# Building the causal row-maximum mask on the GpSimd engine instead of loading it from DRAM

A Trainium2 kernel in raw Bass, reviewed for correctness before it was run.

## The reference

~~~python
import numpy as np
import jax
import jax.numpy as jnp
def _softmax(x, axis=-1):
    return jax.nn.softmax(x, axis=axis)
def _gelu(x):
    return jax.nn.gelu(x, approximate=True)
def _silu(x):
    return jax.nn.silu(x)
def _sigmoid(x):
    return jax.nn.sigmoid(x)
def _layernorm(x, axis=-1, eps=1e-05):
    m = jnp.mean(x, axis=axis, keepdims=True)
    v = jnp.var(x, axis=axis, keepdims=True)
    return (x - m) / jnp.sqrt(v + eps)
def _scatter_add(tgt, idx, src, axis=0):
    return tgt.at[idx].add(src)
def _segment_sum(src, seg, n):
    return jax.ops.segment_sum(src, seg, n)
kernel_name = 'mk_sandwich_d1_jaxref_r4_3dfba7'
def setup_inputs(seed: int=0):
    np.random.seed(seed)
    _w = jnp.asarray
    def _L0_attn_setup():
        import jax, jax.numpy as jnp
        import numpy as np
        import math
        EMBED_DIM = 512
        NUM_HEADS = 16
        HEAD_DIM = EMBED_DIM // NUM_HEADS
        SCALE = 1.0 / math.sqrt(HEAD_DIM)
        _BASE = 2.0 ** (-2.0 ** (-(math.log2(NUM_HEADS) - 3)))
        ALIBI_SLOPES = np.array([_BASE ** i for i in range(1, NUM_HEADS + 1)], dtype=np.float32)
        key = jax.random.key(seed)
        ks = jax.random.split(key, 7)
        B, L, D, R_KV, R_Q = (2, 512, EMBED_DIM, 128, 384)
        std = 0.02
        return {'hidden_states': jax.random.normal(ks[0], (B, L, D), jnp.float32), 'Wq_down': jax.random.normal(ks[1], (R_Q, D), jnp.float32) * std, 'Wq_up': jax.random.normal(ks[2], (NUM_HEADS * HEAD_DIM, R_Q), jnp.float32) * std, 'Wkv_down': jax.random.normal(ks[3], (R_KV, D), jnp.float32) * std, 'k_up': jax.random.normal(ks[4], (NUM_HEADS, R_KV, HEAD_DIM), jnp.float32) * std, 'v_up': jax.random.normal(ks[5], (NUM_HEADS, R_KV, HEAD_DIM), jnp.float32) * std, 'Wo': jax.random.normal(ks[6], (D, D), jnp.float32) * std}
    _L0_attn_in = _L0_attn_setup()
    def _L0_ffn_setup():
        import jax, jax.numpy as jnp
        import numpy as np
        _FP4_LUT = jnp.array([0.0, 0.5, 1.0, 1.5, 2.0, 3.0, 4.0, 6.0, -0.0, -0.5, -1.0, -1.5, -2.0, -3.0, -4.0, -6.0], dtype=jnp.float32)
        GROUP_SIZE = 128
        EPS = 1e-06
        def _dequant_fp4(packed_i32, scales_f16, group_size):
            out_f, in_p = packed_i32.shape
            w = packed_i32.astype(jnp.uint32)
            shifts = jnp.arange(8, dtype=jnp.uint32) * 4
            nib = w[:, :, None] >> shifts & jnp.uint32(15)
            vals = _FP4_LUT[nib.astype(jnp.int32)].reshape(out_f, in_p * 8)
            s = scales_f16.astype(jnp.float32).T
            s_full = jnp.repeat(s, group_size, axis=1)
            return vals * s_full
        key = jax.random.key(seed)
        k1, k2, k3, k4, k5 = jax.random.split(key, 5)
        B, S, H, I = (4, 512, 512, 1408)
        x = jax.random.normal(k1, (B, S, H), dtype=jnp.float32)
        gate_up_packed = jax.random.randint(k2, (2 * I, H // 8), 0, 2147483647, dtype=jnp.int32)
        gate_up_scales = jax.random.uniform(k3, (H // GROUP_SIZE, 2 * I), dtype=jnp.float32).astype(jnp.float16)
        down_packed = jax.random.randint(k4, (H, I // 8), 0, 2147483647, dtype=jnp.int32)
        down_scales = jax.random.uniform(k5, (I // GROUP_SIZE, H), dtype=jnp.float32).astype(jnp.float16)
        return {'x': x, 'gate_up_packed': gate_up_packed, 'gate_up_scales': gate_up_scales, 'down_packed': down_packed, 'down_scales': down_scales}
    _L0_ffn_in = _L0_ffn_setup()
    _d = {'L0_attn_hidden_states': _L0_attn_in['hidden_states'], 'L0_attn_Wq_down': _L0_attn_in['Wq_down'], 'L0_attn_Wq_up': _L0_attn_in['Wq_up'], 'L0_attn_Wkv_down': _L0_attn_in['Wkv_down'], 'L0_attn_k_up': _L0_attn_in['k_up'], 'L0_attn_v_up': _L0_attn_in['v_up'], 'L0_attn_Wo': _L0_attn_in['Wo'], 'L0_ffn_gate_up_packed': _L0_ffn_in['gate_up_packed'], 'L0_ffn_gate_up_scales': _L0_ffn_in['gate_up_scales'], 'L0_ffn_down_packed': _L0_ffn_in['down_packed'], 'L0_ffn_down_scales': _L0_ffn_in['down_scales']}
    _x0 = _d['L0_attn_hidden_states']
    _d['L0_attn_hidden_states'] = jax.random.normal(jax.random.fold_in(jax.random.key(seed), 1), (16, 512, 512), dtype=_x0.dtype)
    del _x0
    return _d
def reference(L0_attn_hidden_states, L0_attn_Wq_down, L0_attn_Wq_up, L0_attn_Wkv_down, L0_attn_k_up, L0_attn_v_up, L0_attn_Wo, L0_ffn_gate_up_packed, L0_ffn_gate_up_scales, L0_ffn_down_packed, L0_ffn_down_scales):
    def _L0_attn_ref(hidden_states, Wq_down, Wq_up, Wkv_down, k_up, v_up, Wo):
        import jax, jax.numpy as jnp
        import numpy as np
        import math
        EMBED_DIM = 512
        NUM_HEADS = 16
        HEAD_DIM = EMBED_DIM // NUM_HEADS
        SCALE = 1.0 / math.sqrt(HEAD_DIM)
        _BASE = 2.0 ** (-2.0 ** (-(math.log2(NUM_HEADS) - 3)))
        ALIBI_SLOPES = np.array([_BASE ** i for i in range(1, NUM_HEADS + 1)], dtype=np.float32)
        B, L, D = hidden_states.shape
        q = hidden_states @ Wq_down.T @ Wq_up.T
        q = q.reshape(B, L, NUM_HEADS, HEAD_DIM).transpose(0, 2, 1, 3)
        c = hidden_states @ Wkv_down.T
        k = jnp.einsum('bsr,hrd->bhsd', c, k_up)
        v = jnp.einsum('bsr,hrd->bhsd', c, v_up)
        scores = jnp.einsum('bhqd,bhkd->bhqk', q, k) * SCALE
        pos = jnp.arange(L)
        dist = jnp.abs(pos[:, None] - pos[None, :]).astype(jnp.float32)
        slopes = jnp.asarray(ALIBI_SLOPES)
        scores = scores - slopes[None, :, None, None] * dist[None, None, :, :]
        causal = pos[:, None] >= pos[None, :]
        scores = jnp.where(causal[None, None], scores, -jnp.inf)
        attn = jax.nn.softmax(scores.astype(jnp.float32), axis=-1).astype(scores.dtype)
        out = jnp.einsum('bhqk,bhkd->bhqd', attn, v)
        out = out.transpose(0, 2, 1, 3).reshape(B, L, D)
        return out @ Wo.T
    def _L0_ffn_ref(x, gate_up_packed, gate_up_scales, down_packed, down_scales):
        import jax, jax.numpy as jnp
        import numpy as np
        _FP4_LUT = jnp.array([0.0, 0.5, 1.0, 1.5, 2.0, 3.0, 4.0, 6.0, -0.0, -0.5, -1.0, -1.5, -2.0, -3.0, -4.0, -6.0], dtype=jnp.float32)
        GROUP_SIZE = 128
        EPS = 1e-06
        def _dequant_fp4(packed_i32, scales_f16, group_size):
            out_f, in_p = packed_i32.shape
            w = packed_i32.astype(jnp.uint32)
            shifts = jnp.arange(8, dtype=jnp.uint32) * 4
            nib = w[:, :, None] >> shifts & jnp.uint32(15)
            vals = _FP4_LUT[nib.astype(jnp.int32)].reshape(out_f, in_p * 8)
            s = scales_f16.astype(jnp.float32).T
            s_full = jnp.repeat(s, group_size, axis=1)
            return vals * s_full
        I = gate_up_packed.shape[0] // 2
        w_gu = _dequant_fp4(gate_up_packed, gate_up_scales, GROUP_SIZE)
        w_down = _dequant_fp4(down_packed, down_scales, GROUP_SIZE)
        gate_up = jnp.einsum('bsh,oh->bso', x, w_gu)
        gate, up = (gate_up[..., :I], gate_up[..., I:])
        h = jax.nn.silu(gate) * up
        y = jnp.einsum('bsi,hi->bsh', h, w_down)
        rms = jnp.sqrt(jnp.mean(y * y, axis=-1, keepdims=True) + EPS)
        return y / rms
    x = L0_attn_hidden_states
    x = x + _layernorm(_L0_attn_ref(_layernorm(x, axis=-1), L0_attn_Wq_down, L0_attn_Wq_up, L0_attn_Wkv_down, L0_attn_k_up, L0_attn_v_up, L0_attn_Wo), axis=-1)
    x = x + _layernorm(_L0_ffn_ref(_layernorm(x, axis=-1), L0_ffn_gate_up_packed, L0_ffn_gate_up_scales, L0_ffn_down_packed, L0_ffn_down_scales), axis=-1)
    return x
_drawn_inputs = setup_inputs
def setup_inputs(seed=0):
    import zlib
    import numpy as np
    out = dict(_drawn_inputs(seed))
    spreads = {}
    factors = {'L0_attn_Wq_down': 4.225, 'L0_attn_Wq_up': 4.171, 'L0_attn_k_up': 4.197}
    for name, (base, spread) in spreads.items():
        noise = np.random.default_rng([zlib.crc32(name.encode()), seed]).standard_normal(out[name].shape)
        drawn = base * np.exp(spread * noise) if base else spread * noise
        out[name] = jnp.asarray(drawn.astype(out[name].dtype))
    for name, factor in factors.items():
        out[name] = (out[name] * factor).astype(out[name].dtype)
    return out
~~~

## The kernel before

This version passed the check below.

Parts that the change does not touch are left out, as marked.

~~~python
from contextlib import ExitStack
import concourse.bass as bass
import numpy as np
from concourse import mybir
B, L, D = 16, 512, 512
H, HD = 16, 32
RQ, RKV = 384, 128
I = 1408
P = 128
NT = L // P
KC = D // P
HG = P // HD
NG = H // HG
MI = I // P
GROUPS = D // P
UNITS = 2 * MI + MI
S_X, S_W, S_WQ, S_W4 = 2.0 ** 4, 2.0 ** 8, 2.0 ** 6, 2.0 ** 6
S_C, S_QK, S_V, S_H = 2.0 ** 4, 2.0 ** 4, 2.0 ** 6, 2.0 ** -8
S_SCORE = S_QK * S_QK
ROW_MAX = 1024.0
FP8_SCALE = 2.0 ** 6
EPS, RMS_EPS = 1e-5, 1e-6
COUNTS = {
    "dense": (0, 18, 52, 52), "free": (0, 18, 52, 52), "hi": (0, 13, 17, 17),
    "mx": (0, 64, 64, 64), "mxfree": (0, 64, 64, 64), "mh": (0, 1, 1, 1), "mrow": (0, 16, 16, 16),
    "st": (0, 64, 64, 64), "exp": (0, 64, 64, 64), "pv": (0, 4, 4, 4), "on": (0, 4, 4, 4),
    "oh": (0, 4, 4, 4), "ol": (0, 4, 4, 4), "stk": (0, 384, 384, 384), "xin": (16, 16, 16, 0),
    "xres": (64, 0, 64, 64), "ln1": (4, 4, 4, 0), "ve": (1, 1, 7, 6), "rs": (1, 1, 7, 6),
    "z2": (0, 0, 4, 4), "add2": (0, 0, 4, 4), "ln3": (0, 0, 4, 4),
    "po": (0, 0, 4, 4), "out0": (16, 0, 32, 32), "out1": (16, 0, 32, 32), "tanh": (0, 0, 11, 11), "hh": (0, 0, 11, 11),
    "hl": (0, 0, 11, 11), "chain": (8, 12, 44, 36),
}
ATT_JOBS = {"P1": 0, "C": 4, "Q": 5, "K": 9, "V": 13, "MT": 17}
BOTH_JOBS = {"P1": 0, "WO": 4, "C": 8, "Q": 9, "K": 13, "V": 17, "X2": 21, "F": 25, "MT": 35, "G": 36, "D": 48}
FFN_JOBS = {"WO": 0, "X2": 4, "F": 8, "D": 30}
F_EARLY = 5
def layer_program(nc, x, wq_down, wq_up_t, wkv_down_t, k_up_t, v_up_t, wo_t, gu_packed, gu_scales,
                  dn_packed, dn_scales, aug_q, aug_k, mask_max, tri, eye32, eye16, eye_big, out):
    f32, f16, bf16 = mybir.dt.float32, mybir.dt.float16, mybir.dt.bfloat16
    i32, fp8 = mybir.dt.int32, mybir.dt.float8e4
    ACT, ALU = mybir.ActivationFunctionType, mybir.AluOpType
    ctx = ExitStack()
    with ctx:
        def sb(name, shape, dt):
            return ctx.enter_context(nc.sbuf_tensor(name, shape, dt))
        wq = sb("wq", [P, 2, KC, D], f16)
        wkv = sb("wkv", [P, 2, KC, RKV], f16)
        kup = sb("kup", [P, 2, D], f16)
        vup = sb("vup", [P, 2, D], f16)
        wo = sb("wo", [P, 2, KC, D], f16)
        wgu = sb("wgu", [P, 2, KC, 2 * I], f16)
        wdn = sb("wdn", [P, 2, MI, D], f16)
        xin = sb("xin", [P, NT, D], f32)
        x1 = sb("x1", [P, NT, D], f32)
        stage = sb("stage", [P, 2, D], f32)
        tb = sb("tb", [P, 2, L], f32)
        rec = sb("rec", [P, L], f32)
        ct = sb("ct", [P, 2, L], f16)
        qst = sb("qst", [P, H, L], f16)
# ... lines 60 to 74 left out
        GUW, DNW = 2 * MI * (D // 8), KC * (I // 8)
        W = GUW + DNW
# ... lines 77 to 91 left out
        sc32 = sb("sc32", [P, 2 * MI * GROUPS + KC * MI], f32)
        mmax = sb("mmax", [P, L], bf16)
        tri_sb = sb("tri_sb", [P, P], f16)
        id32 = sb("id32", [P, P], f32)
        id16 = sb("id16", [P, P], f16)
        idbig = sb("idbig", [P, P], f16)
        ones = sb("ones", [P, HD], f32)
        mcol = sb("mcol", [P, H * NT], f32)
        mh = sb("mh", [P, H * NT], f16)
        mrow = sb("mrow", [H * NT, P], f16)
        half = sb("half", [P, NT], f32)
        st6 = {n: sb("st6_" + n, [P, NT, 6], f32) for n in ("ln1", "ln2", "ln3", "lo")}
        mv = {n: sb("mv_" + n, [P, NT, 2], f32) for n in ("ln1", "ln2", "ln3", "lo")}
        ve = {n: sb("ve_" + n, [P, NT], f32) for n in ("ln1", "ln2", "ln3", "lo")}
        rs = {n: sb("rs_" + n, [P, NT], f32) for n in ("ln1", "ln2", "ln3", "lo")}
        def ps(name):
            return ctx.enter_context(nc.psum_tensor(name, [P, 512], f32))
        dense = [ps(f"dense{i}") for i in range(4)]
        score = [ps(f"score{i}") for i in range(2)]
        psO, psSum = ps("psO"), ps("psSum")
        sem = {n: ctx.enter_context(nc.semaphore("s_" + n)) for n in COUNTS}
        s_w = ctx.enter_context(nc.semaphore("s_w"))
        s_w4 = ctx.enter_context(nc.semaphore("s_w4"))
        s_const = ctx.enter_context(nc.semaphore("s_const"))
        s_aug = ctx.enter_context(nc.semaphore("s_aug"))
        s_passed_v = ctx.enter_context(nc.semaphore("s_passed_v"))
        s_passed_t = ctx.enter_context(nc.semaphore("s_passed_t"))
        s_ones = ctx.enter_context(nc.semaphore("s_ones"))
        s_half = ctx.enter_context(nc.semaphore("s_half"))
        s_bits = ctx.enter_context(nc.semaphore("s_bits"))
        s_prep_mm = ctx.enter_context(nc.semaphore("s_prep_mm"))
        s_prep_hi = ctx.enter_context(nc.semaphore("s_prep_hi"))
        s_prep_lo = ctx.enter_context(nc.semaphore("s_prep_lo"))
        s_raw_hi = ctx.enter_context(nc.semaphore("s_raw_hi"))
        s_raw_lo = ctx.enter_context(nc.semaphore("s_raw_lo"))
        s_blk_a = ctx.enter_context(nc.semaphore("s_blk_a"))
        s_blk_v = ctx.enter_context(nc.semaphore("s_blk_v"))
        def val(name, t, k):
            pre, n0, nb, n_last = COUNTS[name]
            if isinstance(t, int) and t == 0:
                return pre + k
            if isinstance(t, int) and t == B:
                return pre + n0 + nb * (B - 2) + n_last + k
            return nb * t + (pre + n0 - nb + k)
        def jobs(t):
            if isinstance(t, int) and t == 0:
                return ATT_JOBS
            return FFN_JOBS if isinstance(t, int) and t == B else BOTH_JOBS
        def job_f(t, m, up):
            j = jobs(t)
            if "G" in j and m >= F_EARLY:
                return j["G"] + 2 * (m - F_EARLY) + up
            return j["F"] + 2 * m + up
        def bank(t, n):
            pre, n0, nb, n_last = COUNTS["dense"]
            start = 0 if isinstance(t, int) and t == 0 else n0
            return (start + n) % 4
        def terms(w, a, n):
            out_ = []
            for c in range(n):
                out_ += [(w(0, c), a(0, c)), (w(0, c), a(1, c)), (w(1, c), a(0, c))]
            return out_
        def block_of(u, g):
            if u < 2 * MI:
                w0, k = (D // 8) * u + 16 * g, GROUPS * u + g
            else:
                m = u - 2 * MI
                w0, k = GUW + (I // 8) * g + 16 * m, 2 * MI * GROUPS + MI * g + m
            return codes8[:, :, 4 * w0:4 * w0 + 64], k
        def unit_dst(u, s):
            if u < 2 * MI:
                return wgu[:, s, :, P * u:P * u + P]
            return wdn[:, s, u - 2 * MI, :].rearrange("p (a b) -> p a b", a=4)
        block = ctx.enter_context(nc.Block())
        @block.tensor
        def _(pe):
            def open_job(t, n):
                if isinstance(t, int) and t == 0 and n < 4:
                    return
                pe.wait_ge(sem["free"], val("free", t, n - 3))
            def products(dst, tt, first=True, last=True):
                for k, (w, a) in enumerate(tt):
                    ins = nc.tensor.matmul(dst, w, a, start=first and k == 0, stop=last and k == len(tt) - 1)
                return ins
            def transposes(t, n, src):
                for i in range(NT):
                    ins = nc.tensor.transpose(dense[bank(t, n)][:, P * i:P * i + P], src(i), id32[:, :])
                ins.then_inc(sem["dense"], 1)
            def prepare():
                pe.wait_ge(s_const, 80)
                pe.wait_ge(s_w, 96)
                for c in range(KC):
                    for r in range(3):
                        ins = nc.tensor.matmul(dense[c][:, :], raw_wqd[:, r, P * c:P * c + P], raw_wqu[:, r, :],
                                               start=r == 0, stop=r == 2)
                    ins.then_inc(s_prep_mm, 1)
                for u in range(UNITS):
                    pe.wait_ge(s_prep_lo, u + 1)
                    pe.wait_ge(s_blk_v if u % 2 else s_blk_a, 4 * (u // 2) + 4)
                    for g in range(4):
                        ins = nc.tensor.transpose(dense[u % 4][:, P * g:P * g + P], wblk[:, u % 4, g, :], id32[:, :])
                    ins.then_inc(s_prep_mm, 1)
                pe.wait_ge(s_prep_lo, KC + UNITS)
                pe.wait_ge(s_raw_lo, 4)
            def step(t, att, ffn, nxt):
                j = jobs(t)
                if att:
                    pe.wait_ge(sem["ln1"], val("ln1", t, 0) if not (isinstance(t, int) and t == 0) else 4)
                    for c in range(KC):
                        open_job(t, j["P1"] + c)
                        transposes(t, j["P1"] + c, lambda i: xin[:, i, P * c:P * c + P])
                if ffn:
                    pe.wait_ge(sem["ol"], val("ol", t, 0))
                    for i in range(NT):
                        open_job(t, j["WO"] + i)
# ... lines 207 to 209 left out
                if att:
                    pe.wait_ge(sem["free"], val("free", t, j["P1"] + 4))
                    open_job(t, j["C"])
                    products(dense[bank(t, j["C"])][:, :],
                             terms(lambda s, c: wkv[:, s, c, :], lambda s, c: xt[:, s, c, :], KC)
                             ).then_inc(sem["dense"], 1)
                    for g in range(NG):
                        open_job(t, j["Q"] + g)
                        products(dense[bank(t, j["Q"] + g)][:, :],
                                 terms(lambda s, c: wq[:, s, c, P * g:P * g + P], lambda s, c: xt[:, s, c, :], KC)
                                 ).then_inc(sem["dense"], 1)
                    pe.wait_ge(sem["free"], val("free", t, j["C"] + 1))
                    for g in range(NG):
                        open_job(t, j["K"] + g)
# ... lines 224 to 231 left out
                if ffn:
                    pe.wait_ge(sem["ln3"], val("ln3", t, 4))
                    for c in range(KC):
                        open_job(t, j["X2"] + c)
                        transposes(t, j["X2"] + c, lambda i: xn2[:, i, P * c:P * c + P])
                    pe.wait_ge(sem["free"], val("free", t, j["X2"] + 4))
                def ffn_up(m, up, a, b):
                    n = job_f(t, m, up)
# ... lines 240 to 246 left out
                def ffn_down(i, part):
# ... lines 248 to 250 left out
                    tt = terms(lambda s, m: ht[:, s, m, P * i:P * i + P], lambda s, m: wdn[:, s, m, :], MI)
                    pe.wait_ge(sem["hl"], val("hl", t, 6 if part == 0 else MI))
                    ins = products(dense[bank(t, n)][:, :], tt[:18] if part == 0 else tt[18:], part == 0, part == 1)
                    if part == 1:
                        ins.then_inc(sem["dense"], 1)
                if not att:
# ... lines 257 to 259 left out
                    for i in range(NT):
                        ffn_down(i, 0)
                        ffn_down(i, 1)
                    return
                if isinstance(t, int) and t == 0:
                    pe.wait_ge(s_aug, 32)
                pe.wait_ge(sem["stk"], val("stk", t, 384))
                for h in range(H):
                    for i in range(NT):
                        k = NT * h + i
                        if k >= 2:
                            pe.wait_ge(sem["mxfree"], val("mxfree", t, k - 1))
                        nc.tensor.matmul(score[k % 2][:, 0:P * (i + 1)], qst[0:P - 1, h, P * i:P * i + P],
                                         kst[0:P - 1, h, 0:P * (i + 1)], start=True, stop=True).then_inc(sem["mx"], 1)
                        slot = 2 * h + i // 2
                        if ffn and i % 2 == 1 and slot < 6 * F_EARLY:
                            part = slot % 3
                            ffn_up(slot // 6, slot % 6 // 3, 4 * part, 4 * part + 4)
                pe.wait_ge(sem["mh"], val("mh", t, 1))
                open_job(t, j["MT"])
                pe.sem_inc(s_passed_t, 1)
                nc.tensor.transpose(dense[bank(t, j["MT"])][0:H * NT, 0:P // 2].bitcast(f16), mh[:, :],
                                    id16[:, :]).then_inc(sem["dense"], 1)
                if ffn:
                    ffn_up(F_EARLY, 0, 0, 12)
                    ffn_up(F_EARLY, 1, 0, 12)
                pe.wait_ge(sem["mrow"], val("mrow", t, 16))
                def filler(s, part):
                    if not ffn:
                        return
                    if s < 10:
                        ffn_up(F_EARLY + 1 + s // 2, s % 2, 6 * part, 6 * part + 6)
                    elif part == 0:
                        ffn_down((s - 10) // 2, (s - 10) % 2)
                for s in range(NG * NT):
                    g, kt = s // NT, s % NT
                    wide = L - P * kt
                    for a in range(HG):
                        h, e = HG * g + a, HG * s + a
                        if e >= 2:
                            pe.wait_ge(sem["exp"], val("exp", t, e - 1))
                        nc.tensor.matmul(score[e % 2][:, 0:wide], kst[:, h, P * kt:P * kt + P],
                                         qst[:, h, P * kt:L], start=True, stop=False)
                        nc.tensor.matmul(score[e % 2][:, 0:P], idbig[:, :], tri_sb[:, :],
                                         start=False, stop=True).then_inc(sem["st"], 1)
                        if a % 2 == 1:
                            filler(s, a // 2)
                    pe.wait_ge(sem["exp"], val("exp", t, HG * s + HG))
                    if kt == 0 and g > 0:
                        pe.wait_ge(sem["on"], val("on", t, g))
                    for a in range(HG):
                        nc.tensor.matmul(psO[HD * a:HD * a + HD, P * kt:L], v[:, kt, HD * (HG * g + a):HD * (HG * g + a) + HD],
# ... lines 312 to 321 left out
            step(0, True, False, True)
            with pe.Fori(1, B - 1) as t:
                step(t, True, True, True)
            step(B - 1, True, True, False)
            step(B, False, True, False)
        @block.scalar
        def _(act):
            def prepare():
                act.wait_ge(s_w, 96)
                for n, (dst, src) in enumerate(((kup[:, 0, :], raw_kup), (vup[:, 0, :], raw_vup),
                                                (wkv[:, 0, :, :], raw_wkv), (wo[:, 0, :, :], raw_wo))):
                    nc.scalar.activation(dst, src, ACT.Copy, scale=S_W).then_inc(s_raw_hi, 1)
                def dequantise(u):
                    act.wait_ge(s_bits, 7)
                    if u >= 4:
                        act.wait_ge(s_prep_mm, KC + u - 3)
                    for g in range(4):
                        src, k = block_of(u, g)
                        nc.scalar.activation(wblk[:, u % 4, g, :].rearrange("p (j e) -> p e j", e=2), src, ACT.Copy,
                                             scale=sc32[:, k:k + 1]).then_inc(s_blk_a, 1)
                def high(n, dst, src, scale):
                    act.wait_ge(s_prep_mm, n + 1)
                    nc.scalar.activation(dst, src, ACT.Copy, scale=scale).then_inc(s_prep_hi, 1)
                for c in range(KC):
                    high(c, wq[:, 0, c, :], dense[c][:, :], S_WQ)
                dequantise(0)
                for u in range(UNITS):
                    if u % 2 == 1 and u + 1 < UNITS:
                        dequantise(u + 1)
                    high(KC + u, unit_dst(u, 0), dense[u % 4][:, :].rearrange("p (a b) -> p a b", a=4), 1.0)
            def step(t, att, ffn, nxt):
                j = jobs(t)
                hi = [0]
                def high(n, dst, scale):
                    act.wait_ge(sem["dense"], val("dense", t, n + 1))
                    nc.scalar.activation(dst, dense[bank(t, n)][:, :], ACT.Copy, scale=scale).then_inc(sem["hi"], 1)
                def tanh(m):
                    if m >= 2:
# ... lines 360 to 412 left out
        def _(dve):
# ... lines 414 to 419 left out
            def linked(t):
                dve.wait_ge(sem["chain"], chain[0] if t is None else val("chain", t, chain[0]))
            def moments(t, name, src, tiles):
                for i in tiles:
                    link(t, nc.vector.bn_stats(st6[name][:, i, :], src(i)))
                linked(t)
                apart()
                for i in tiles:
                    link(t, nc.vector.bn_aggr(mv[name][:, i, :], st6[name][:, i, :]))
                linked(t)
            def normalise(name, dst, src, i):
                return nc.vector.tensor_scalar(dst, src, mv[name][:, i, 0:1], rs[name][:, i:i + 1],
                                               ALU.subtract, ALU.mult)
            def prepare():
# ... lines 434 to 444 left out
                bits(ts(bits1, packed, 0x70707070, 2, ALU.bitwise_and, ALU.logical_shift_right))
                bits(ts(bits2, packed, -0x7F7F7F80, None, ALU.bitwise_and))
                dve.wait_ge(s_bits, 5)
                bits(nc.vector.tensor_tensor(codes[:, 1, :], bits1, bits2, ALU.bitwise_or))
                bits(ts(sc32[:, :], sc16[:, :], FP8_SCALE * S_W4, None, ALU.mult))
                dve.wait_ge(s_bits, 7)
                def low(n, dst, src, scale, hi):
                    dve.wait_ge(s_prep_hi, n + 1)
                    nc.vector.scalar_tensor_tensor(dst, src, scale, hi, ALU.mult, ALU.subtract).then_inc(s_prep_lo, 1)
                def dequantise(u):
                    if u >= 4:
                        dve.wait_ge(s_prep_mm, KC + u - 3)
                    for g in range(4):
                        src, k = block_of(u, g)
                        nc.vector.tensor_scalar(wblk[:, u % 4, g, :].rearrange("p (j e) -> p e j", e=2), src,
                                                sc32[:, k:k + 1], None, ALU.mult).then_inc(s_blk_v, 1)
                for c in range(KC):
                    low(c, wq[:, 1, c, :], dense[c][:, :], S_WQ, wq[:, 0, c, :])
                for n, (dst, src, hi) in enumerate(((kup[:, 1, :], raw_kup, kup[:, 0, :]),
                                                    (vup[:, 1, :], raw_vup, vup[:, 0, :]),
                                                    (wkv[:, 1, :, :].rearrange("p a b -> p (a b)"), kf[:, 0:D],
# ... lines 466 to 468 left out
                    dve.wait_ge(s_raw_hi, n + 1)
                    nc.vector.scalar_tensor_tensor(dst, src, S_W, hi, ALU.mult, ALU.subtract).then_inc(s_raw_lo, 1)
                dequantise(1)
                for u in range(UNITS):
                    if u % 2 == 0 and u + 3 < UNITS:
                        dequantise(u + 3)
                    low(KC + u, unit_dst(u, 1), dense[u % 4][:, :].rearrange("p (a b) -> p a b", a=4), 1.0,
                        unit_dst(u, 0))
                dve.wait_ge(sem["xin"], 16)
                moments(None, "ln1", lambda i: xin[:, i, :], range(NT))
                nc.vector.tensor_scalar(ve["ln1"][:, :], mv["ln1"][:, :, 1], EPS, None, ALU.add).then_inc(sem["ve"], 1)
                dve.wait_ge(sem["rs"], 1)
                for i in range(NT):
                    normalise("ln1", xin[:, i, :], xin[:, i, :], i).then_inc(sem["ln1"], 1)
            def step(t, att, ffn, nxt):
# ... lines 484 to 486 left out
                his = {"P1": 0, "C": 4, "Q": 5, "K": 9, "X2": 13 if att else 0}
                def low(kind, i, dst, scale, hi):
                    n = j[kind] + i
                    dve.wait_ge(sem["dense"], val("dense", t, n + 1))
                    dve.wait_ge(sem["hi"], val("hi", t, his[kind] + i + 1))
                    nc.vector.scalar_tensor_tensor(dst, dense[bank(t, n)][:, :], scale, hi, ALU.mult,
                                                   ALU.subtract).then_inc(sem["free"], 1)
                def ask_rstd(name):
                    n_ve[0] += 1
                    scale = {"ln1": 1.0, "ln2": (S_V * S_W) ** 2, "ln3": 1.0}[name]
                    nc.vector.tensor_scalar(ve[name][:, :], mv[name][:, :, 1], EPS * scale, None,
                                            ALU.add).then_inc(sem["ve"], 1)
                def gate(m):
# ... lines 500 to 564 left out
                if att:
                    for i in range(NT):
                        n = j["V"] + i
                        dve.wait_ge(sem["dense"], val("dense", t, n + 1))
                        nc.vector.tensor_scalar(v[:, i, :], dense[bank(t, n)][:, :], S_V / (S_C * S_W), None,
                                                ALU.mult).then_inc(sem["free"], 1)
                if ffn:
                    dve.wait_ge(sem["rs"], val("rs", t, 2))
                    for i in range(NT):
                        normalise("ln3", xn2[:, i, :], x1[:, i, :], i).then_inc(sem["ln3"], 1)
                    n_ve[0] = 2
                    for c in range(KC):
                        low("X2", c, x2t[:, 1, c, :], S_X, x2t[:, 0, c, :])
                if not att:
                    for m in range(MI):
                        gate(m)
                        up(m)
                        h_low(m)
                    for i in range(NT):
                        out_tile(i)
                    return
                for h in range(H):
                    for i in range(NT):
                        k = NT * h + i
                        dve.wait_ge(sem["mx"], val("mx", t, k + 1))
                        apart()
                        wide = P * (i + 1)
                        nc.vector.tensor_tensor_reduce(out=score[k % 2][:, 0:wide], in0=score[k % 2][:, 0:wide],
                                                       in1=mmax[:, L - wide:L], scale=1.0, scalar=-3e38,
                                                       op0=ALU.add, op1=ALU.max,
                                                       accum_out=mcol[:, k:k + 1]).then_inc(sem["mxfree"], 1)
                    if ffn and h % 3 == 2 and h // 3 < F_EARLY:
                        gate(h // 3)
                    if ffn and h % 3 == 0 and h > 0:
                        up(h // 3 - 1)
                    if ffn and h % 3 == 1 and h > 1:
                        h_low((h - 4) // 3)
                dve.wait_ge(sem["mxfree"], val("mxfree", t, H * NT))
                nc.vector.tensor_scalar(mh[:, :], mcol[:, :], -1.0 / ROW_MAX, None, ALU.mult).then_inc(sem["mh"], 1)
                n = j["MT"]
                dve.wait_ge(sem["dense"], val("dense", t, n + 1))
                nc.vector.tensor_copy(mrow[:, :], dense[bank(t, n)][0:H * NT, 0:P // 2].bitcast(f16)
                                      ).then_inc(sem["free"], 1)
# ... lines 608 to 611 left out
                for s in range(NG * NT):
                    if s % NT == 0 and s > 0:
                        o_norm(s // NT - 1)
                    if ffn and s % 2 == 1 and 3 <= s <= 11:
                        h_low(F_EARLY + 1 + (s - 3) // 2)
                    if ffn and s == 0:
                        h_low(F_EARLY)
                    if ffn and s % 2 == 1 and s <= 9:
                        gate(F_EARLY + 1 + (s - 1) // 2)
                    if ffn and s % 2 == 0 and 2 <= s <= 10:
                        up(F_EARLY + 1 + (s - 2) // 2)
                    if s % NT == 1 and s > 1:
                        o_low(s // NT - 1)
                    if nxt and s == 3:
                        dve.wait_ge(sem["xin"], val("xin", t, 16))
                        moments(t, "ln1", lambda i: xin[:, i, :], range(NT))
                        ask_rstd("ln1")
                    if nxt and s == 5:
                        dve.wait_ge(sem["rs"], val("rs", t, n_ve[0]))
                        for i in range(NT):
                            normalise("ln1", xin[:, i, :], xin[:, i, :], i).then_inc(sem["ln1"], 1)
                    if ffn and s in (12, 14):
                        out_tile((s - 12) // 2)
                o_norm(NG - 1)
# ... lines 636 to 645 left out
            step(B, False, True, False)
        @block.gpsimd
        def _(pool):
            def power(t, name, k, i0=0, i1=NT):
                pool.wait_ge(sem["ve"], k if t is None else val("ve", t, k))
                nc.gpsimd.tensor_tensor(rs[name][:, i0:i1], ve[name][:, i0:i1], half[:, 0:i1 - i0],
                                        ALU.pow).then_inc(sem["rs"], 1)
            def step(t, att, ffn, nxt):
                k = 0
                if ffn:
                    power(t, "ln2", 1)
                    pool.wait_ge(sem["xres"], val("xres", t, 0))
                    for i in range(NT):
                        pool.wait_ge(sem["z2"], val("z2", t, i + 1))
                        nc.gpsimd.tensor_tensor(x1[:, i, :], x1[:, i, :], z[:, i, :], ALU.add).then_inc(sem["add2"], 1)
                    power(t, "ln3", 2)
                    k = 2
                if nxt:
                    power(t, "ln1", k + 1)
                    k += 1
                if ffn:
                    for i in range(NT):
                        power(t, "lo", k + i + 1, i, i + 1)
                        pool.wait_ge(sem["free"], val("free", t, jobs(t)["D"] + i + 1))
                        nc.gpsimd.tensor_tensor(stage[:, i % 2, :], stage[:, i % 2, :], x1[:, i, :],
                                                ALU.add).then_inc(sem["po"], 1)
            pool.wait_ge(s_half, 1)
            power(None, "ln1", 1)
            step(0, True, False, True)
            with pool.Fori(1, B - 1) as t:
                step(t, True, True, True)
            step(B - 1, True, True, False)
            step(B, False, True, False)
        @block.sync
        def _(sp):
            rows = lambda a: a.rearrange("(i p) d -> p i d", p=P)
            def step(t, att, ffn, nxt):
                j = jobs(t)
                if nxt:
                    sp.wait_ge(sem["dense"], val("dense", t, j["P1"] + 4))
                    sp.dma_start(xin[:, :, :], rows(x[t + 1, :, :])).then_inc(sem["xin"], 16)
                if att:
                    for last, hi, dst, slots in ((j["Q"] + 4, 0, qst, (0, 1, 0)), (j["K"] + 4, 2, kst, (0, 0, 1))):
                        sp.wait_ge(sem["free"], val("free", t, last))
                        for slot, s in enumerate(slots):
                            for a in range(HG):
                                sp.dma_start(
                                    dst[HD * slot:HD * slot + HD, :, :].rearrange("p (g a) l -> p g a l", a=HG)[:, :, a, :],
                                    qk[HD * a:HD * a + HD, hi + s, :, :]).then_inc(sem["stk"], 16)
                    sp.wait_ge(sem["free"], val("free", t, j["MT"] + 1))
                    sp.dma_start(qst[P - 1:P, :, :].rearrange("p h (i q) -> p (h i) q", q=P),
                                 mrow[:, :]).then_inc(sem["mrow"], 16)
                if ffn:
                    for i in range(NT):
                        sp.wait_ge(sem["po"], val("po", t, i + 1))
                        sp.dma_start(out[t - 1, P * i:P * i + P, :], stage[:, i % 2, :]).then_inc(sem[f"out{i % 2}"], 16)
                        if att:
                            sp.dma_start(x1[:, i, :], x[t, P * i:P * i + P, :]).then_inc(sem["xres"], 16)
            sp.sem_inc(sem["out0"], 16)
            sp.sem_inc(sem["out1"], 16)
            sp.dma_start(raw_wqd, wq_down.rearrange("(r p) d -> p r d", p=P)).then_inc(s_w, 16)
            sp.dma_start(raw_wqu, wq_up_t.rearrange("(r p) d -> p r d", p=P)).then_inc(s_w, 16)
            sp.dma_start(qf[:, 6 * D:8 * D].rearrange("p (a b) -> p a b", a=2)[:, 0, :], k_up_t).then_inc(s_w, 16)
            sp.dma_start(qf[:, 6 * D:8 * D].rearrange("p (a b) -> p a b", a=2)[:, 1, :], v_up_t).then_inc(s_w, 16)
            sp.dma_start(raw_wkv, wkv_down_t.rearrange("(r p) d -> p r d", p=P)).then_inc(s_w, 16)
            sp.dma_start(raw_wo, wo_t.rearrange("(r p) d -> p r d", p=P)).then_inc(s_w, 16)
            for k, (dst, src) in enumerate((
                    (packed[:, 0:GUW].rearrange("p (u w) -> p u w", w=D // 8), gu_packed.rearrange("(u p) w -> p u w", p=P)),
                    (packed[:, GUW:W].rearrange("p (u w) -> p u w", w=I // 8), dn_packed.rearrange("(u p) w -> p u w", p=P)),
                    (sc16[:, 0:2 * MI * GROUPS].rearrange("p (u g) -> p u g", g=GROUPS), gu_scales.rearrange("(u p) g -> p u g", p=P)),
                    (sc16[:, 2 * MI * GROUPS:].rearrange("p (u g) -> p u g", g=MI), dn_scales.rearrange("(u p) g -> p u g", p=P)))):
                sp.dma_start(dst, src).then_inc(s_w4, 16)
            for dst, src in ((mmax, mask_max), (tri_sb, tri), (id32, eye32), (id16, eye16), (idbig, eye_big)):
                sp.dma_start(dst[:, :], src).then_inc(s_const, 16)
            sp.dma_start(xin[:, :, :], rows(x[0, :, :])).then_inc(sem["xin"], 16)
            for i in range(NT):
                sp.dma_start(x1[:, i, :], x[0, P * i:P * i + P, :]).then_inc(sem["xres"], 16)
            sp.wait_ge(s_prep_lo, KC)
            sp.wait_ge(s_raw_lo, 4)
            sp.dma_start(qst[96:P - 1, :, :], aug_q[0:HD - 1, :, :]).then_inc(s_aug, 16)
            sp.dma_start(kst[96:P, :, :], aug_k).then_inc(s_aug, 16)
            step(0, True, False, True)
            with sp.Fori(1, B - 1) as t:
                step(t, True, True, True)
            step(B - 1, True, True, False)
            step(B, False, True, False)
            sp.wait_ge(sem["out0"], 16 + 32 * B)
            sp.wait_ge(sem["out1"], 16 + 32 * B)
def constants():
    import ml_dtypes
    slopes = np.array([(2.0 ** (-2.0 ** (-(np.log2(H) - 3)))) ** i for i in range(1, H + 1)], np.float32)
    aug_q = np.zeros((HD, H, L), np.float16)
    aug_k = np.zeros((HD, H, L), np.float16)
    pos = np.arange(L, dtype=np.float16)
    left = slopes.astype(np.float64) * S_SCORE
    for n in range(3):
        part = left.astype(np.float16)
        left = left - part
        aug_q[2 * n] = part[:, None]
        aug_k[2 * n] = pos[None]
        aug_q[2 * n + 1] = -pos[None]
        aug_k[2 * n + 1] = part[:, None]
    aug_k[HD - 1] = ROW_MAX
    p, c = np.arange(P)[:, None], np.arange(L)[None]
    mask_max = np.where(c - (L - P) > p, -1e30, 0.0).astype(ml_dtypes.bfloat16)
    tri = np.where(np.arange(P)[None] < p, -60000.0, 0.0).astype(np.float16)
    eye = np.eye(P)
    return {"aug_q": aug_q, "aug_k": aug_k, "mask_max": mask_max, "tri": tri,
            "eye32": eye.astype(np.float32), "eye16": eye.astype(np.float16), "eye_big": (1024 * eye).astype(np.float16)}
def kernel(L0_attn_hidden_states, L0_attn_Wq_down, L0_attn_Wq_up, L0_attn_Wkv_down, L0_attn_k_up, L0_attn_v_up,
           L0_attn_Wo, L0_ffn_gate_up_packed, L0_ffn_gate_up_scales, L0_ffn_down_packed, L0_ffn_down_scales):
    import concourse.bacc as bacc
    from concourse.bass_utils import run_bass_kernel_spmd
    a = np.asarray
    arrays = {
        "x": a(L0_attn_hidden_states),
        "wq_down": a(L0_attn_Wq_down), "wq_up_t": a(L0_attn_Wq_up).T, "wkv_down_t": a(L0_attn_Wkv_down).T,
        "k_up_t": a(L0_attn_k_up).transpose(1, 0, 2).reshape(RKV, D),
        "v_up_t": a(L0_attn_v_up).transpose(1, 0, 2).reshape(RKV, D),
        "wo_t": a(L0_attn_Wo).T,
        "gu_packed": a(L0_ffn_gate_up_packed), "gu_scales": a(L0_ffn_gate_up_scales).T,
        "dn_packed": a(L0_ffn_down_packed), "dn_scales": a(L0_ffn_down_scales).T,
        **constants(),
    }
    arrays = {n: np.ascontiguousarray(v) for n, v in arrays.items()}
    nc = bacc.Bacc("TRN2", target_bir_lowering=False, num_devices=1)
    aps = {n: nc.dram_tensor(n, v.shape, mybir.dt.from_np(v.dtype), kind="ExternalInput").ap() for n, v in arrays.items()}
    out = nc.dram_tensor("out", (B, L, D), mybir.dt.float32, kind="ExternalOutput").ap()
    nc.disable_value_cache = True
    layer_program(nc, *aps.values(), out)
    r = run_bass_kernel_spmd(nc, [arrays], core_ids=[0])
    return r.results[0]["out"]
~~~

## The change

The additive mask used by the row-maximum pass is a fixed pattern, so it need not be a kernel input. GpSimd now clears `mmax` and fills its strictly upper part with -1e30 by one `affine_select` at the start of the program. A new semaphore `s_mask` orders the two GpSimd instructions and lets the Vector engine wait for the finished mask once, before the first batch item's row-maximum loop. The host-side constant, its DRAM tensor and its share of the `s_const` count are removed.

~~~diff
--- before.py
+++ after.py
@@ -34,9 +34,9 @@
 BOTH_JOBS = {"P1": 0, "WO": 4, "C": 8, "Q": 9, "K": 13, "V": 17, "X2": 21, "F": 25, "MT": 35, "G": 36, "D": 48}
 FFN_JOBS = {"WO": 0, "X2": 4, "F": 8, "D": 30}
 F_EARLY = 5
 def layer_program(nc, x, wq_down, wq_up_t, wkv_down_t, k_up_t, v_up_t, wo_t, gu_packed, gu_scales,
-                  dn_packed, dn_scales, aug_q, aug_k, mask_max, tri, eye32, eye16, eye_big, out):
+                  dn_packed, dn_scales, aug_q, aug_k, tri, eye32, eye16, eye_big, out):
     f32, f16, bf16 = mybir.dt.float32, mybir.dt.float16, mybir.dt.bfloat16
     i32, fp8 = mybir.dt.int32, mybir.dt.float8e4
     ACT, ALU = mybir.ActivationFunctionType, mybir.AluOpType
     ctx = ExitStack()
@@ -115,8 +115,9 @@
         s_const = ctx.enter_context(nc.semaphore("s_const"))
         s_aug = ctx.enter_context(nc.semaphore("s_aug"))
         s_passed_v = ctx.enter_context(nc.semaphore("s_passed_v"))
         s_passed_t = ctx.enter_context(nc.semaphore("s_passed_t"))
+        s_mask = ctx.enter_context(nc.semaphore("s_mask"))
         s_ones = ctx.enter_context(nc.semaphore("s_ones"))
         s_half = ctx.enter_context(nc.semaphore("s_half"))
         s_bits = ctx.enter_context(nc.semaphore("s_bits"))
         s_prep_mm = ctx.enter_context(nc.semaphore("s_prep_mm"))
@@ -177,9 +178,9 @@
                 for i in range(NT):
                     ins = nc.tensor.transpose(dense[bank(t, n)][:, P * i:P * i + P], src(i), id32[:, :])
                 ins.then_inc(sem["dense"], 1)
             def prepare():
-                pe.wait_ge(s_const, 80)
+                pe.wait_ge(s_const, 64)
                 pe.wait_ge(s_w, 96)
                 for c in range(KC):
                     for r in range(3):
                         ins = nc.tensor.matmul(dense[c][:, :], raw_wqd[:, r, P * c:P * c + P], raw_wqu[:, r, :],
@@ -582,8 +583,10 @@
                         h_low(m)
                     for i in range(NT):
                         out_tile(i)
                     return
+                if isinstance(t, int) and t == 0:
+                    dve.wait_ge(s_mask, 2)
                 for h in range(H):
                     for i in range(NT):
                         k = NT * h + i
                         dve.wait_ge(sem["mx"], val("mx", t, k + 1))
@@ -668,8 +671,12 @@
                         power(t, "lo", k + i + 1, i, i + 1)
                         pool.wait_ge(sem["free"], val("free", t, jobs(t)["D"] + i + 1))
                         nc.gpsimd.tensor_tensor(stage[:, i % 2, :], stage[:, i % 2, :], x1[:, i, :],
                                                 ALU.add).then_inc(sem["po"], 1)
+            nc.gpsimd.memset(mmax[:, :], 0.0).then_inc(s_mask, 1)
+            pool.wait_ge(s_mask, 1)
+            nc.gpsimd.affine_select(out=mmax[:, :], in_=mmax[:, :], compare_op=ALU.is_ge, fill=-1e30, base=L - P,
+                                    pattern=[[-1, L]], channel_multiplier=1).then_inc(s_mask, 1)
             pool.wait_ge(s_half, 1)
             power(None, "ln1", 1)
             step(0, True, False, True)
             with pool.Fori(1, B - 1) as t:
@@ -714,9 +721,9 @@
                     (packed[:, GUW:W].rearrange("p (u w) -> p u w", w=I // 8), dn_packed.rearrange("(u p) w -> p u w", p=P)),
                     (sc16[:, 0:2 * MI * GROUPS].rearrange("p (u g) -> p u g", g=GROUPS), gu_scales.rearrange("(u p) g -> p u g", p=P)),
                     (sc16[:, 2 * MI * GROUPS:].rearrange("p (u g) -> p u g", g=MI), dn_scales.rearrange("(u p) g -> p u g", p=P)))):
                 sp.dma_start(dst, src).then_inc(s_w4, 16)
-            for dst, src in ((mmax, mask_max), (tri_sb, tri), (id32, eye32), (id16, eye16), (idbig, eye_big)):
+            for dst, src in ((tri_sb, tri), (id32, eye32), (id16, eye16), (idbig, eye_big)):
                 sp.dma_start(dst[:, :], src).then_inc(s_const, 16)
             sp.dma_start(xin[:, :, :], rows(x[0, :, :])).then_inc(sem["xin"], 16)
             for i in range(NT):
                 sp.dma_start(x1[:, i, :], x[0, P * i:P * i + P, :]).then_inc(sem["xres"], 16)
@@ -731,9 +738,8 @@
             step(B, False, True, False)
             sp.wait_ge(sem["out0"], 16 + 32 * B)
             sp.wait_ge(sem["out1"], 16 + 32 * B)
 def constants():
-    import ml_dtypes
     slopes = np.array([(2.0 ** (-2.0 ** (-(np.log2(H) - 3)))) ** i for i in range(1, H + 1)], np.float32)
     aug_q = np.zeros((HD, H, L), np.float16)
     aug_k = np.zeros((HD, H, L), np.float16)
     pos = np.arange(L, dtype=np.float16)
@@ -745,13 +751,11 @@
         aug_k[2 * n] = pos[None]
         aug_q[2 * n + 1] = -pos[None]
         aug_k[2 * n + 1] = part[:, None]
     aug_k[HD - 1] = ROW_MAX
-    p, c = np.arange(P)[:, None], np.arange(L)[None]
-    mask_max = np.where(c - (L - P) > p, -1e30, 0.0).astype(ml_dtypes.bfloat16)
-    tri = np.where(np.arange(P)[None] < p, -60000.0, 0.0).astype(np.float16)
+    tri = np.where(np.arange(P)[None] < np.arange(P)[:, None], -60000.0, 0.0).astype(np.float16)
     eye = np.eye(P)
-    return {"aug_q": aug_q, "aug_k": aug_k, "mask_max": mask_max, "tri": tri,
+    return {"aug_q": aug_q, "aug_k": aug_k, "tri": tri,
             "eye32": eye.astype(np.float32), "eye16": eye.astype(np.float16), "eye_big": (1024 * eye).astype(np.float16)}
 def kernel(L0_attn_hidden_states, L0_attn_Wq_down, L0_attn_Wq_up, L0_attn_Wkv_down, L0_attn_k_up, L0_attn_v_up,
            L0_attn_Wo, L0_ffn_gate_up_packed, L0_ffn_gate_up_scales, L0_ffn_down_packed, L0_ffn_down_scales):
     import concourse.bacc as bacc
~~~

## The check

The check is the build for the chip, then a run in the instruction-level simulator with its race detector on. The run must end, and the outputs must be finite and agree with the reference within bounds. The ways it can end:

A. it passes
B. a data race: two accesses to the same memory (SBUF, PSUM or DRAM) that nothing orders, a PSUM bank conflict among them
C. a semaphore race: a wait that different increments can meet, or an increment or clear that is not ordered with a wait and can change what the wait sees
D. deadlock or hang: instructions wait on each other for ever, whether the build finds the cycle, the simulator stops, or the run times out
E. NaN or inf turns up in an output or on the way
F. wrong values: finite, but they differ from the reference by more than the check allows
G. a read of memory that was never written or still holds another tile's data, or an access out of bounds
H. the build refuses the kernel: no space, an operand or instruction that the hardware rules do not allow, or a check of the builder such as low-precision accumulation
I. the chip stops the program with an error

## The review, before the run

**Mask contents.** The old constant held -1e30 where `c - (L - P) > p` and 0 elsewhere. The new call evaluates `base + channel_multiplier*p + pattern` = 384 + p - c and keeps the input, 0, where that is `is_ge` 0. It fills where 384 + p - c < 0, which is c - 384 > p, the same set.
- At p=0, c=384 the expression is 0, so the diagonal is kept. At c=385 it is -1, so the element is filled.
- At p=127, c=511 it is 0, kept. Columns 0 to 383 are always at least 1, kept.
- The reader slices `mmax[:, L - wide:L]`, so the diagonal block lands on the last 128 columns for every `i`, as before.
- -1e30 is finite in bf16, and the scores are far smaller in magnitude.

**Order inside GpSimd.** `affine_select` reads in place what `memset` wrote. The memset increments `s_mask` to 1 and `pool.wait_ge(s_mask, 1)` stands between them, so the order does not rest on program order. The output has exactly the input's access pattern.

**GpSimd to Vector.** The only visible reader of `mmax` outside GpSimd is the `tensor_tensor_reduce` in the Vector `step`. Before its loop at t = 0 stands `dve.wait_ge(s_mask, 2)`. Two increments of 1 exist in all, both on Pool and both outside the `Fori`, and the second follows the first. Value 2 therefore means that the select has completed. Later trips need no wait, because the Vector stream has already passed it and nothing writes `mmax` again. The old path was indirect (PE waits on `s_const`, then `mx` reaches the Vector engine). Its `s_const` wait would not cover a Pool producer, and the new wait replaces it.

**Semaphore race on `s_mask`.** No clear and no second producer exist. The wait for 1 can be met only by the memset, since the select is issued after that wait.

**`s_const`.** The DMA list falls from five entries to four, 4 × 16 = 64, and the PE wait is `pe.wait_ge(s_const, 64)`. It is the full count, so no partial DMA completion can satisfy it. `tri_sb`, `id32`, `id16` and `idbig` are all matmul or transpose operands, and PE is the waiter. A second wait for 80 in code not shown would hang. The visible Vector and Scalar code has no use for these constants, and the row-maximum loop had no `s_const` wait of its own.

**Deadlock.** Pool's new work waits only on its own memset and comes before `pool.wait_ge(s_half, 1)`. Nothing blocks it. The Vector preparation needs `rs` from Pool for `ln1`, and Pool reaches `power(None, "ln1", 1)` after two short instructions. There is no cycle.

**Aliasing.** `mmax` is its own `sb("mmax", [P, L], bf16)`. The staging views of the preparation come from other names such as `qf`, `kf` and `packed`. The early Pool write should meet no raw weights.

**Arguments.** `arrays` now ends with `aug_q, aug_k, tri, eye32, eye16, eye_big`. The signature of `layer_program` has the same order followed by `out`, so `*aps.values()` binds correctly. `tri` is written with `np.arange(P)[:, None]` in place of `p`, with identical values. `ml_dtypes`, `p` and `c` have no remaining use in `constants`.

**Hardware rules.** Both GpSimd operands are in SBUF and PSUM is not touched. The tile covers all 128 partitions, so each core works on its own 16. One more semaphore leaves the total below the 256 on the core, of which some are reserved.

**Least trusted place.** The `affine_select` call deserves the least trust: its acceptance of a bf16 tile in place with a float fill, and its sign convention. The form is regular and the arithmetic agrees. The second doubt is an unseen wait on `s_const`.

Chances: A 91%, B 2%, C 1%, D 2%, E 0.5%, F 1.5%, G 0.5%, H 1.3%, I 0.2%.

Forecast: A

## The result

The version passed the check.

## Which parts matter

Each of these was run through the same check:

- the change without its part at lines 181 to 586 (from `pe.wait_ge(s_const, 80)`) of the kernel before: deadlocked ("DeadlockException: Deadlock detected! / simulate(): machine quiescent with 31 timeline(s) still parked — deadlock: /   core 0 I-4392: parked on SemWait { wait: SyncWait { sync_type: semaphore, id: 139, ant_name: Some("s_prep_mm"), wait_mode: sem_ge_imm, wait_value: Some(1), wait_reg: None }, receive_overhead_ns: 8 }")
- the change without its part at lines 672 to 672 (from `pool.wait_ge(s_half, 1)`) of the kernel before: deadlocked ("DeadlockException: Deadlock detected! / simulate(): machine quiescent with 53 timeline(s) still parked — deadlock: /   core 0 I-387: parked on DeviceAcquire { device: Engine { engine: PE, component: WAIT_STAGE }, role: OTHER, parts: DeviceParts { mask: 65535, mode: 0 } }")

## Why

The pass settles this exact version in the simulator. The two runs with a part left out bear on the semaphore counts only.

**The `s_const` count.** The DMA loop now issues four transfers, so `s_const` ends at 4 × 16 = 64. PE waits with `pe.wait_ge(s_const, 64)` at the head of its `prepare`, before the first preparation matmul and its `s_prep_mm` increment. The Scalar engine waits later in its own stream, in `high`, for `act.wait_ge(s_prep_mm, n + 1)`, which is 1 for n = 0.

The first partial run kept the wait for 80 and dropped the Vector wait. PE then never reaches the matmuls, and the tool names a timeline parked on `s_prep_mm` with `wait_value: Some(1)`. In the visible code that is the Scalar wait. The holder is PE, standing earlier at a wait for 80 that can reach only 64.

**The `s_mask` count.** Pool increments it twice, once at the memset and once at the select, both before `pool.wait_ge(s_half, 1)` and outside the `Fori`. Vector waits with `dve.wait_ge(s_mask, 2)` in the step for t = 0, before its row-maximum loop.

The second partial run removed both increments, and the program deadlocked. The code explains it. Vector stops at that wait and issues no `mxfree` increment, and PE needs `pe.wait_ge(sem["mxfree"], val("mxfree", t, k - 1))` from k = 2 on. The printed line shows only a PE wait stage, one of 53 parked timelines, so the link to `s_mask` comes from the code, not from the message.

**Order of the writes and reads of `mmax`.** The select reads what the memset wrote, with `pool.wait_ge(s_mask, 1)` between them. Only the select can raise the count to 2, so the Vector wait means a finished mask. The visible code never writes `mmax` again, so the one wait at t = 0 covers all later trips of that in-order stream. A Vector wait for 1 would by itself have shown only the memset complete (not run).

**The mask values.** The select keeps 0 where 384 + p - c ≥ 0, which is the complement of the old condition `c - (L - P) > p`. Two slips would have damaged it:
- A strict comparison would mask the diagonal. Row 0 of tile i = 0 would then have no allowed column, `mcol` would be about -1e30, and `mh`, an f16 tile holding `mcol` times -1/1024, would overflow (not run).
- A base of 0 would mask all of columns 384 to 511. Those are the only ones that tile i = 0 reads through `mmax[:, L - wide:L]` (not run).

**Arguments.** `mask_max` left the dictionary and the signature together, so `*aps.values()` still binds in order.

**Not settled.** No run removes the Vector wait alone: the first partial run also keeps the wait for 80 and deadlocks in the preparation before the Vector wait could matter. No run removes `pool.wait_ge(s_mask, 1)` alone. Whether either omission would be reported as a race is not run.

## On a chip

The pass does not show that `affine_select` on silicon handles a bf16 tile in place with this fill and sign convention; nothing shown covers that instruction on the chip. The order between the two Pool instructions rests on the code's semaphore wait, which is the form that the Trainium skill's "GPSIMD Engine Reference" asks for when one Pool instruction depends on what another core wrote in the one before.

## The review in hindsight

The forecast of A was right. The deciding steps were the two counts: four DMAs of 16 against a wait for 64, and two Pool increments against a Vector wait for 2, with nothing else raising `s_mask`.

The review's remark that a second wait for 80 in code not shown "would hang" agrees with the first partial run, in which the PE wait itself was left at 80. Its evaluation of 384 + p - c at the corners p = 0, c = 384 and 385, and p = 127, c = 511 settled the arithmetic under the sign convention it assumed, and the pass agrees.

It named the `affine_select` call as the least trusted place and left 9% for failures of every kind, a fair margin for a change that rests on an instruction it could check only by arithmetic. On aliasing it wrote that the early write "should meet no raw weights". Some of the lines that define the staging views are left out, so that guarded wording was right. No real flaw stands out.

## What to carry to other kernels

When a constant moves from a DMA load to an on-chip build, recount the semaphore that the load used to raise: a wait left at the old total parks its engine, and the deadlock message may name a different engine further down the chain. Give the new producer its own semaphore, order its dependent instructions by a wait, and make the reader wait for the full count. Check that every such increment is really issued, since a wait without its producer also deadlocks.
